# A change to a kernel

A Trainium2 kernel in raw Bass. Each change is traced through the code before it is run; then its result is given, and at the end why.

## The inputs

From the reference program:

~~~python
kernel_name = 'mk_seq_postln_d2_jaxref_r8_af72a7'
~~~

The reference program's inputs, by name, type and shape:

~~~text
L0_attn_x: float32 [2, 1024, 256]
L0_attn_Wq: float32 [256, 256]
L0_attn_bq: float32 [256]
L0_attn_Wk: float32 [256, 64]
L0_attn_bk: float32 [64]
L0_attn_Wv: float32 [256, 64]
L0_attn_bv: float32 [64]
L0_attn_Wo: float32 [256, 256]
L0_attn_bo: float32 [256]
L0_attn_alpha: float32 [16]
L0_ffn_weight: float32 [256, 256]
L0_ffn_bias: float32 [256]
L1_attn_Wq: float32 [256, 256]
L1_attn_bq: float32 [256]
L1_attn_Wk: float32 [256, 256]
L1_attn_bk: float32 [256]
L1_attn_Wv: float32 [256, 256]
L1_attn_bv: float32 [256]
L1_attn_Wo: float32 [256, 256]
L1_attn_bo: float32 [256]
L1_ffn_gate_w: float32 [8, 256]
L1_ffn_wg: float32 [8, 256, 128]
L1_ffn_wu: float32 [8, 256, 128]
L1_ffn_wd: float32 [8, 128, 256]
L1_ffn_sg: float32 [256, 256]
L1_ffn_su: float32 [256, 256]
L1_ffn_sd: float32 [256, 256]
~~~

## The kernel

This version passes the check below. Parts that the changes do not touch are left out, as marked.

~~~python
from contextlib import ExitStack
import numpy as np
import concourse.bass as bass
from concourse import mybir
F32 = mybir.dt.float32
BF16 = mybir.dt.bfloat16
I32 = mybir.dt.int32
U32 = mybir.dt.uint32
ACT = mybir.ActivationFunctionType
ALU = mybir.AluOpType
AX = mybir.AxisListType
P = 128
C = 256
T = 1024
NB = 2
TPB = T // P
CT = 4
CH = CT * P
NT = NB * TPB
NC = NT // CT
HEADS = 16
HD = 16
GH = 4
NG = HEADS // GH
NI = NB * NG
# ... lines 26 to 28 left out
KEYS_OF = {0: 1, 1: GH}
TILES = {0: 3, 1: 4}
# ... lines 31 to 33 left out
Q_PARTS = (0, 0, 0, 1, 1, 2)
K_PARTS = (0, 1, 2, 0, 1, 0)
NSLOT = len(Q_PARTS)
ROWS = NSLOT * HD
KDIM = ROWS + 3
NY = HEADS + NG
# ... lines 40 to 42 left out
class Count:
    def __init__(self, eng, sem, base=0):
        self.eng, self.sem, self.base, self.n = eng, sem, base, 0
# ... lines 46 to 48 left out
    def then(self, ins):
        self.inc(ins)
        self.eng.wait_ge(self.sem, FIRST + self.base + self.n)
def build(nc, a, out):
    ctx = ExitStack()
    with ctx:
        def sb(name, shape, dt=F32):
            return ctx.enter_context(nc.sbuf_tensor(name, shape, dt))
        def sem(name):
            return ctx.enter_context(nc.semaphore(name))
        ps = ctx.enter_context(nc.psum_tensor("ps", [P, 8, 512], F32))
# ... lines 60 to 68 left out
        vres = sb("vres", [P, NI, TPB, GH * HD])
        raw = sb("raw", [P, CH])
        vstat = sb("vstat", [P, 2, TPB, GH, 32])
# ... lines 72 to 79 left out
        b_v = sb("b_v0", [P, NG * HD])
# ... lines 81 to 83 left out
        alpha = sb("alpha", [P, NY])
        hsum = sb("hsum", [P, 12])
        hsumb = sb("hsumb", [P, 32], BF16)
        parity = sb("parity", [P, 2])
        stats = sb("stats", [P, 2, CT, 6])
# ... lines 89 to 94 stand in the diff
        norms = sb("norms", [P, NC])
        guard = sb("guard", [P, 4])
        flag = sb("flag", [P, 1], I32)
        tq = parts_mem[:, 0:6144].bitcast(BF16).rearrange("p (m t n) -> p m t n", m=3, t=2)
        tk = parts_mem[:, 6144:12288].bitcast(BF16).rearrange("p (m t n) -> p m t n", m=3, t=2)
        tk0 = parts_mem[:, 6144:9216].bitcast(BF16).rearrange("p (m t n) -> p m t n", m=3, t=1)
        spare = parts_mem[:, 9216:12288]
# ... lines 102 to 107 stand in the diff
        wd = parts_mem[:, 4096:6144].rearrange("p (e n) -> p e n", e=EXPERTS)
        sg = parts_mem[:, 6144:6656].rearrange("p (k n) -> p k n", k=2)
        su = parts_mem[:, 6656:7168].rearrange("p (k n) -> p k n", k=2)
        sd = parts_mem[:, 7168:7680].rearrange("p (k n) -> p k n", k=2)
        qT = ops_mem[:, 0:4096].bitcast(BF16).rearrange("p (b h n) -> p b h n", b=2, h=GH)
        kT = ops_mem[:, 4096:8192].bitcast(BF16).rearrange("p (b h n) -> p b h n", b=2, h=GH)
# ... lines 114 to 142 left out
        ysp = probs_mem[:, 5120:5360].bitcast(BF16).rearrange("p (b t n) -> p b t n", b=2, t=CT)
# ... lines 144 to 163 left out
        def loop_sem(name, by=FIRST):
# ... lines 165 to 167 left out
        def alone(eng):
            eng.sem_inc(s_alone, 1)
        def on(engine):
            def keep(f):
                programs[engine].append(f)
                return f
            return keep
# ... lines 175 to 200 left out
        def loaded(eng, group):
            eng.wait_ge(s_load[group], 16 * len(loads[group]))
        @on("sync")
        def _(sp):
            for group, copies in loads.items():
                for dst, src in copies:
                    sp.dma_start(dst, src).then_inc(s_load[group], 16)
# ... lines 208 to 215 left out
        class Norm:
# ... lines 217 to 220 left out
            def sum(self, banks, summed, c=None, w=None):
                c, w = self.c if c is None else c, self.w if w is None else w
                nc.vector.tensor_tensor(w, ps[:, banks:banks + 2, :].rearrange("p k (t n) -> p (k t) n", n=C),
                                        xres[:, bass.ds(c * CT, CT), :], ALU.add).then_inc(summed, 1)
# ... lines 225 to 256 left out
        def mxfp4(k, x, o, rows, buffers, between=None):
# ... lines 258 to 284 left out
        def chunks(eng, body):
# ... lines 286 to 297 left out
        def add_bias(m, layer, s_xb):
            nc.gpsimd.tensor_tensor(x_of(m), x_of(m), b_o[layer][:, None, :].to_broadcast([P, CT, C]),
                                    ALU.add).then_inc(s_xb, 1)
        def stage_y(pool, m, layer, s_proj, s_yst, s_xb):
            pool.wait_ge(s_proj, FIRST + m)
            alone(pool)
            nc.gpsimd.tensor_tensor(yst, y_of(m, 0), y_of(m, 1), ALU.add).then_inc(s_yst, 1)
# ... lines 305 to 312 left out
        class FirstChunk:
# ... lines 314 to 336 left out
            def sum(self, dve, m=0):
# ... lines 338 to 346 left out
                dve.sem_inc(self.s_proj, 1)
                dve.sem_inc(self.s_summed, 1)
            def norm(self, dve):
                self.of = Norm(dve, 0, self.s_dve_norm, first_w, 1)
                self.of.stats()
                dve.sem_inc(self.s_scale, 1)
# ... lines 353 to 355 left out
        class Gates:
# ... lines 357 to 367 left out
            def exp(self, act, m):
                act.wait_ge(self.s_shift, FIRST + m + 1)
                nc.scalar.activation(small[:, 2, 0:32], small[:, 1, 0:32], ACT.Exp).then_inc(self.s_soft, 1)
# ... lines 371 to 440 left out
            def first_xT(self, dve):
# ... lines 442 to 444 left out
                dve.sem_inc(self.s_xt_ps, 1)
                dve.wait_ge(self.s_half_xT, 2)
                dve.sem_inc(self.s_xT, 1)
                dve.wait_ge(self.s_unused, 1)
# ... lines 449 to 454 stand in the diff
        def decide(dve):
            nc.vector.tensor_reduce(guard[:, 0:1], alpha[:, 0:HEADS], AX.X, ALU.max, apply_absolute_value=True
# ... lines 457 to 459 left out
        def head():
            NTL = TILES[0]
            NU = NTL * NC
            s_yn = loop_sem("s_yn")
            s_a, s_a_read, s_rot, s_kept, s_sq = sem("s_a0"), sem("s_a_read"), sem("s_rot0"), sem("s_kept"), sem("s_sq0")
            s_n2, s_n2_read = sem("s_n2"), sem("s_n2_read")
            s_ysp, s_ynt, s_ynk = sem("s_ysp"), sem("s_ynt"), sem("s_ynk")
            s_bc, s_qn = sem("s_bc"), sem("s_qn")
# ... lines 468 to 470 left out
            A, R, S, N = 0, 2, 4, 7
            LATER = 7
            ORDER = [(m, n) for m in range(NC) for n in range(NTL + 1) if n < NTL or m < 2] + [(2, NTL), (3, NTL)]
            AT = {mn: o for o, mn in enumerate(ORDER)}
            def unit(u):
                return u // NTL, u % NTL
            def part(u, term):
                m, n = unit(u)
# ... lines 479 to 488 stand in the diff
                def room(m, n):
                    if AT[m, n] >= 2:
                        pe.wait_ge(s_a_read, AT[m, n] - 1)
                def projected(u):
                    m, n = unit(u)
                    room(m, n)
                    for kk in range(2):
                        last = nc.tensor.matmul(ps[:, A + AT[m, n] % 2, :], w0qkv[:, kk, n * P:(n + 1) * P],
                                                xT0[:, kk, m * CH:(m + 1) * CH], start=kk == 0, stop=kk == 1)
                    last.then_inc(s_a, 1)
                def values(m):
                    room(m, NTL)
                    for t in range(CT):
                        for kk in range(2):
                            last = nc.tensor.matmul(ps[:, A + AT[m, NTL] % 2, t * 64:(t + 1) * 64],
                                                    xT0[:, kk, m * CH + t * P:m * CH + (t + 1) * P],
                                                    w0qkv[:, kk, 3 * P:3 * P + 64], start=kk == 0, stop=kk == 1)
                    last.then_inc(s_a, 1)
# ... lines 507 to 511 left out
                def rotate(u):
                    pe.wait_ge(s_a_read, AT[unit(u)] + 1)
                    nc.tensor.matmul(ps[:, R + u % 2, :], perm[:, :], u_sin[:, u % 2, :], start=False, stop=True
                                     ).then_inc(s_rot, 1)
# ... lines 516 to 524 stand in the diff
                                                hsum[:, 0:8] if n < 2 else hsum[:, 8:12], start=True, stop=True)
# ... lines 526 to 532 stand in the diff
                                                   ysp[:, m % 2, t, :], identb[:, :])
                    last.then_inc(s_ynt, 1)
                def spread_factors(u):
                    m, n = unit(u)
                    pe.wait_ge(s_ynk, m + 1)
                    if u >= 3:
                        pe.wait_ge(s_rest, u - 2)
                    nc.tensor.matmul(ps[:, S + u % 3, :], spread[:, n, :], ynT[:, m % 2, :], start=True, stop=True
                                     ).then_inc(s_bc, 1)
                loaded(pe, "qkv")
                for u in range(NU):
# ... lines 544 to 555 left out
                    if u >= 2:
                        if u == 2:
                            loaded(pe, "head")
                        lengths(u - 2)
                    if u < 2 * NTL and u % NTL == NTL - 1:
                        values(u // NTL)
                rotate(NU - 1)
# ... lines 563 to 584 stand in the diff
                    nc.scalar.activation(sq0[:, u % 8, :], ps[:, R + u % 2, :], ACT.Square).then_inc(s_sq, 1)
                def keep_hi(u):
                    act.wait_ge(s_qn, u + 1)
                    nc.scalar.copy(part(u, 0), ps[:, S + u % 3, :]).then_inc(s_hi, 1)
# ... lines 589 to 594 stand in the diff
                        act.wait_ge(s_bc, NTL * (m - 1))
                    nc.scalar.copy(ynT[:, m % 2, :], turned_factors(m)).then_inc(s_ynk, 1)
                for u in range(NU):
                    if u >= LATER and (u - LATER) % NTL == 0:
                        keep_factors((u - LATER) // NTL)
                    if u >= 1:
                        keep(u - 1)
                    if u >= LATER:
                        keep_hi(u - LATER)
                    if u >= LATER + 1:
                        keep_mid(u - LATER - 1)
# ... lines 606 to 621 stand in the diff
                keep_mid(10)
                keep_mid(11)
                loaded(act, "late")
            @on("gpsimd")
            def _(pool):
                nc.gpsimd.memset(vstat[:, 0, :, :, HD:32], 1.0)
                nc.gpsimd.memset(vstat[:, 1, :, :, 0:HD], 1.0)
                nc.gpsimd.memset(rsum[:, :, :, :], 0.0)
                for u in range(NU):
# ... lines 631 to 636 stand in the diff
                def turned(u):
                    m, n = unit(u)
                    dve.wait_ge(s_a, AT[m, n] + 1)
                    dve.wait_ge(s_begun, u + 1)
                    for o, r in ((ps[:, R + u % 2, :], 0), (u_sin[:, u % 2, :], 1)):
                        last = vec.scalar_tensor_tensor(out=o, in0=ps[:, A + AT[m, n] % 2, :],
# ... lines 643 to 645 left out
                    last.then_inc(s_a_read, 1)
                def normalised(u):
                    dve.wait_ge(s_bc, u + 1)
                    dve.wait_ge(s_kept, u + 1)
                    vec.tensor_tensor(ps[:, S + u % 3, :], ps[:, S + u % 3, :], rot(u), ALU.mult).then_inc(s_qn, 1)
# ... lines 651 to 656 left out
                def values(m):
                    dve.wait_ge(s_a, AT[m, NTL] + 1)
                    dst = vres[:, m // 2 * NG:(m // 2 + 1) * NG, m % 2 * CT:(m % 2 + 1) * CT, 0:HD]
                    bias = b_v[:, :].rearrange("p (g n) -> p g n", g=NG)
                    bank = A + AT[m, NTL] % 2
                    for t in range(CT):
                        last = vec.tensor_tensor(dst[:, :, t, :],
# ... lines 664 to 679 stand in the diff
                    k = Count(dve, s_yn, m * YN_COUNT + YN_HALF)
# ... lines 681 to 695 stand in the diff
                for u in range(NU):
                    turned(u)
                    if u < 2 * NTL and u % NTL == NTL - 1:
                        if u < NTL:
                            loaded(dve, "head")
                            decide(dve)
                        values(u // NTL)
                    if u >= LATER:
# ... lines 704 to 727 stand in the diff
                less_hi(10)
# ... lines 729 to 735 stand in the diff
                yield
            return banks_free
# ... lines 738 to 749 left out
        class Operands:
            def __init__(self, layer):
                self.layer = layer
# ... lines 753 to 762 stand in the diff
                s = self.s_stacked[buf]
                sp.wait_ge(s_parts[self.layer], TILES[self.layer] * 2 * (b + 1))
                if i >= 2:
                    sp.wait_ge(self.s_scores, NEXP * (i - 1))
                for n in range(NSLOT):
                    for j in range(2):
                        sp.dma_start(qT[n * HD:n * HD + HD, buf, j::2, :],
                                     tq[32 * g + HD * j:32 * g + HD * j + HD, Q_PARTS[n], :, toks]).then_inc(s, 16)
                    if self.layer == 0:
                        sp.dma_start(kT[n * HD:n * HD + HD, buf, 0, :],
                                     tk0[32 * g:32 * g + HD, K_PARTS[n], 0, toks]).then_inc(s, 16)
                        continue
                    for j in range(2):
# ... lines 776 to 785 stand in the diff
            def no_shift(self, sp):
                for h in range(GH):
                    sp.dma_start(shiftT[32 * h:32 * h + 3, :, :],
# ... lines 789 to 797 stand in the diff
            if layer == 1:
                s_over, s_guard = sem("s_over"), sem("s_guard")
# ... lines 800 to 808 left out
            def fill(dve):
                vec = nc.vector
                dve.wait_ge(ops.s_zero, 16 * GH)
                for b in range(NB):
                    for h in range(GH):
# ... lines 814 to 821 left out
                        for r in range(NR):
                            g, t = r // TPB, r % TPB
                            dve.wait_ge(s_row, FIRST + n * NR + r + 1)
                            rows = ps[:, 2 * (r % 2):2 * (r % 2) + 2, :].rearrange("p b n -> p (b n)")
                            k.then(vec.tensor_tensor(masked, rows[:, P * t:P * t + P], tri[:, :], ALU.add))
                            o = smax[:, b * NG + g, t, h:h + 1]
                            if t == 0:
                                k.then(vec.tensor_reduce(o, masked, AX.X, ALU.max))
                                dve.sem_inc(s_read, 1)
                            else:
                                vec.tensor_reduce(rowmax[:, 0:1], masked, AX.X, ALU.max)
                                k.then(vec.tensor_reduce(rowmax[:, 1:2], rows[:, 0:P * t], AX.X, ALU.max))
                                dve.sem_inc(s_read, 1)
# ... lines 835 to 853 left out
            def _(dve):
                vec = nc.vector
                if layer == 1:
                    dve.wait_ge(s_over, 1)
                    vec.tensor_reduce(guard[0:1, 2:4], ps[0:1, 7, 0:P].rearrange("p (h n) -> p h n", h=2), AX.X, ALU.max
                                      ).then_inc(s_guard, 1)
                    dve.wait_ge(s_guard, 1)
                    vec.tensor_tensor(guard[0:1, 1:2], guard[0:1, 2:3], guard[0:1, 3:4], ALU.mult).then_inc(s_guard, 1)
                    dve.wait_ge(s_guard, 2)
                    vec.tensor_scalar(flag[0:1, :], guard[0:1, 1:2], (4.0 * BOUND) ** 2, None,
                                      ALU.is_gt).then_inc(s_flag[1], 1)
                dve.wait_ge(s_flag[layer], 1)
                large = dve.value_load(flag[0:1, 0:1], min_val=0, max_val=1)
                with dve.If(large > 0):
                    fill(dve)
                dve.sem_inc(ops.s_decided, 1)
            @on("tensor")
            def _(pe):
# ... lines 872 to 878 left out
                with pe.If(large["tensor"] > 0):
                    for b in range(NB):
                        for h in range(GH):
                            n = b * NSETS + h
                            pe.wait_ge(s_taken, FIRST + n + 1)
                            for r in range(NR):
                                g, t = r // TPB, r % TPB
                                w = P * (t + 1)
                                rows = slice(32 * g, 32 * g + 32)
# ... lines 888 to 896 left out
                    for i in range(NI):
                        pe.wait_ge(s_pad, FIRST + i + 1)
                        pe.wait_ge(s_kept, FIRST + i)
                        for t in range(TPB):
                            last = nc.tensor.transpose(ps[:, 4, :].bitcast(BF16)[:, t * P:(t + 1) * P],
                                                       pad[:, t, :, :].rearrange("p h n -> p (h n)"), identb[:, :])
                        last.then_inc(s_padT, 1)
# ... lines 904 to 910 stand in the diff
            s_av = sem(f"s_av{layer}")
            s_out_ps = sem(f"s_out_ps{layer}")
# ... lines 913 to 915 left out
            score_scale = 1.0 if layer == 0 else 0.25
            AV = 6
# ... lines 918 to 924 stand in the diff
                sp.wait_ge(ops.s_zero, 16 * GH)
# ... lines 926 to 936 stand in the diff
            def normalise(dve, i, c):
                buf = i % 2
# ... lines 939 to 941 left out
                sums = den[:, :].rearrange("p (j r) -> p j r", r=32)[:, :, HD * (1 - buf):HD * (1 - buf) + 1]
                k.then(nc.vector.reciprocal(rsum[:, buf, :, buf:buf + 1], sums))
                k.then(nc.vector.transpose(den[:, :].rearrange("p (j a r) -> p j a r", a=2, r=HD),
                                           rsum[:, buf, :, :, None].to_broadcast([P, CH // 32, 2, HD])))
                nc.vector.tensor_tensor(yT[:, i, c * CH:(c + 1) * CH], raw[:, :], den[:, :],
                                        ALU.mult).then_inc(s_y, 1)
# ... lines 948 to 956 stand in the diff
                    if layer == 0 and i == NI - 1:
# ... lines 958 to 964 stand in the diff
                        ahead.second_norm(dve, norm)
                    normalise(dve, i, 0)
# ... lines 967 to 1000 left out
            def _(pe):
                def scores(i, s):
                    c, kt = STEPS[s]
                    lo = CH - width(s)
                    buf = i % 2
# ... lines 1006 to 1017 left out
                def values_product(i, s):
                    c, kt = STEPS[s]
                    lo = P * max(kt - 4 * c, 0)
# ... lines 1021 to 1026 left out
                    for h in range(GH):
                        last = nc.tensor.matmul(ps[32 * h:32 * h + 32, AV, lo:CH],
                                                vstat[:, i % 2, kt, h if kh == GH else 0, :],
                                                probs[:, s % PRING, h, 0:CH - lo],
                                                start=kt == 0, stop=kt == 4 * c + 3)
                    if kt == 4 * c + 3:
                        last.then_inc(s_out_ps, 1)
                    else:
# ... lines 1035 to 1048 stand in the diff
                            ahead.beside(pe, i, s)
                        if gates and not more and s in FIRST_GATES:
# ... lines 1051 to 1063 left out
            def _(act):
                for i in range(NI):
                    for s, (c, kt) in enumerate(STEPS):
                        if layer == 1 and i == 0 and s == 0:
                            act.wait_ge(s_parts[1], TILES[1] * NC)
                            act.wait_ge(s_v, 2 * NC)
                        lo = P * max(kt - 4 * c, 0)
# ... lines 1071 to 1077 left out
                        for j in range(GH // TOGETHER[s]):
# ... lines 1079 to 1085 left out
                            else:
                                banks = banks[:, :, 0:CH - lo]
# ... lines 1088 to 1090 left out
            @on("gpsimd")
            def _(pool):
# ... lines 1093 to 1099 stand in the diff
                        pool.wait_ge(s_exp, i * NEXP + EXPS[s + 1])
                        alone(pool)
                        block_ = probs[:, s % PRING, :, 0:P]
                        nc.gpsimd.affine_select(out=block_, in_=block_, compare_op=ALU.is_ge, fill=0.0, base=0,
                                                pattern=[[0, GH], [1, P]], channel_multiplier=-1
                                                ).then_inc(s_mask, 1)
                        if layer == 0 and d == 3:
                            if i == 1:
                                loaded(pool, "x")
                                loaded(pool, "late")
                            if i in (1, 2, 3, 5):
# ... lines 1111 to 1117 stand in the diff
                                ahead.with_bias(pool, 0)
# ... lines 1119 to 1126 left out
                if layer == 1:
                    pool.wait_ge(first.s_half_y, NG)
                    nc.gpsimd.sem_inc(first.s_yst, 2)
            if finish:
                def stacked(sp):
                    for buf in range(2):
                        sp.wait_ge(ops.s_stacked[buf], 16 * sum(ops.count(i) for i in range(buf, NI, 2)))
# ... lines 1134 to 1139 left out
        class Ahead:
# ... lines 1141 to 1169 left out
            def stage(self, pool, m):
                dst = first_ysts[m] if m < 2 else yst
                nc.gpsimd.tensor_tensor(dst, y_of(m, 0), y_of(m, 1), ALU.add).then_inc(self.s_yst, 1)
# ... lines 1173 to 1218 left out
            def half_sum(self, dve, n, half, o, c):
                dve.wait_ge(self.s_half, 2 * n + half + 1)
                nc.vector.tensor_tensor(o[:, 2 * half:2 * half + 2, :], ps[:, 7, :].rearrange("p (t n) -> p t n", n=C),
                                        x_of(c)[:, 2 * half:2 * half + 2, :], ALU.add).then_inc(self.s_half_sum, 1)
            def sum(self, dve, m, half):
                dve.wait_ge(self.s_xb, m + 1)
                self.half_sum(dve, m, half, y_sums[m], m)
                if half:
                    dve.wait_ge(self.s_half_sum, 2 * m + 2)
                    dve.sem_inc(self.s_summed, 1)
# ... lines 1229 to 1245 left out
            def second_sum(self, dve):
# ... lines 1247 to 1252 left out
                dve.sem_inc(self.s_ffn_sum, 1)
# ... lines 1254 to 1263 left out
        def middle(ahead, bank_free, outputs_there):
            NTL = TILES[1]
# ... lines 1266 to 1270 left out
            s_a, s_turned, s_begun, s_rot = sem("s_a1"), sem("s_turned1"), sem("s_begun1"), sem("s_rot1")
# ... lines 1272 to 1275 left out
            YF, A, R, B = 0, 2, 4, 6
# ... lines 1277 to 1280 left out
            def _(pe):
# ... lines 1282 to 1308 left out
                def values(c, half):
                    pe.wait_ge(s_xT1, c + 1)
                    if c > 0:
                        pe.wait_ge(s_turned, NTL * c - 1 + half)
                    for t in range(2):
                        for kk in range(2):
                            last = nc.tensor.matmul(ps[:, A + half, t * C:(t + 1) * C],
                                                    xT1[:, kk, (2 * half + t) * P:(2 * half + t + 1) * P],
                                                    w1qkv[:, kk, 512:768], start=kk == 0, stop=kk == 1)
                    last.then_inc(s_vps, 1)
                def projected(c, n):
                    u = NTL * c + n
                    if n < 2:
                        pe.wait_ge(s_v, 2 * c + n + 1)
# ... lines 1323 to 1327 left out
                    last.then_inc(s_a, 1)
# ... lines 1329 to 1338 left out
                def lengths(c):
                    pe.wait_ge(s_sq, NTL * (c + 1))
# ... lines 1341 to 1383 left out
            def _(act):
                def turned_back(c):
# ... lines 1386 to 1388 left out
                    nc.scalar.copy(aT, ps[:, YF, :].bitcast(BF16).rearrange("p (k n) -> p k n", k=2)).then_inc(s_aT, 1)
# ... lines 1390 to 1395 left out
                def x_turned(c):
                    act.wait_ge(s_xt_ps, c + 1)
                    if c > 0:
                        act.wait_ge(s_a, NTL * c)
                    nc.scalar.copy(xT1, ps[:, B:B + 2, :]).then_inc(s_xT1, 1)
                def keep_values(c):
                    for half in range(2):
                        act.wait_ge(s_vps, 2 * c + half + 1)
                        t0 = c % 2 * CT + 2 * half
                        nc.scalar.copy(
                            vres[:, c // 2 * NG:(c // 2 + 1) * NG, t0:t0 + 2, :].rearrange("p g t n -> p t g n"),
                            ps[:, A + half, :].rearrange("p (t g n) -> p t g n", t=2, g=NG)).then_inc(s_v, 1)
                def keep_hi(c, n):
                    u = NTL * c + n
                    act.wait_ge(s_rot, u + 1)
                    nc.scalar.copy(part(c, n, 0), ps[:, R + u % 2, :]).then_inc(s_hi, 1)
                    if c > 0:
                        act.wait_ge(s_nps, c)
                    nc.scalar.activation(sq1[:, n, :], ps[:, R + u % 2, :], ACT.Square).then_inc(s_sq, 1)
                def keep_mid(c, n):
                    u = NTL * c + n
                    act.wait_ge(s_rest, u + 1)
                    nc.scalar.copy(part(c, n, 1), rest[:, u % 2, :]).then_inc(s_mid, 1)
# ... lines 1419 to 1441 left out
            def _(pool):
                def keep_lo(c, n):
                    u = NTL * c + n
                    pool.wait_ge(s_mid, u + 1)
                    nc.gpsimd.tensor_tensor(part(c, n, 2), rest[:, u % 2, :], part(c, n, 1), ALU.subtract
                                            ).then_inc(s_lo, 1)
                outputs_there(pool, 2)
                pool.wait_ge(ops[0].s_scores, NEXP * (NI - 1))
                ahead.stage(pool, 2)
                ahead.with_bias(pool, 1)
                outputs_there(pool, 3)
                for c in range(NC):
                    for n in range(NTL):
                        if c == 0 and n == 1:
                            pool.wait_ge(s_proj, 1)
                            ahead.stage(pool, 3)
                        keep_lo(c, n)
                    if c + 2 < NC:
                        ahead.with_bias(pool, c + 2)
            @on("vector")
            def _(dve):
                vec = nc.vector
                def rotated(c, n):
                    u = NTL * c + n
                    dve.wait_ge(s_a, u + 1)
# ... lines 1467 to 1483 left out
                def norms_of(c):
# ... lines 1485 to 1498 left out
                    dve.sem_inc(s_scale, 1)
# ... lines 1500 to 1519 left out
                vec.tensor_tensor(b_o[1][:, :], ps[:, YF, 0:C], b_o[1][:, :], ALU.add).then_inc(s_bo, 1)
# ... lines 1521 to 1540 left out
        def load_experts(heads_split):
            @on("sync")
            def _(sp):
                heads_split(sp)
                for dst, src in expert_weights["first"]:
                    sp.dma_start(dst, src).then_inc(s_exp_w, 16)
                for dst, src in expert_weights["second"]:
                    sp.dma_start(dst, src).then_inc(s_down_w, 16)
        def tail(first, gates_of, bank_free, outputs_there, layer=1):
# ... lines 1550 to 1559 left out
            def _(sp):
                o = out.rearrange("(t p) n -> p t n", p=P)
                with sp.Fori(0, NC - 1) as c:
                    sp.wait_ge(s_o, FIRST + c + 1)
                    sp.dma_start(o[:, bass.ds(c * CT, CT), :], obuf).then_inc(s_stored, 16)
                for half in range(2):
                    sp.wait_ge(s_o, FIRST + NC + half)
                    t = NT - CT + 2 * half
                    sp.dma_start(o[:, t:t + 2, :], obuf[:, 2 * half:2 * half + 2, :]).then_inc(s_stored, 16)
                sp.wait_ge(s_stored, 16 + 16 * (NC + 1))
            @on("gpsimd")
            def _(pool):
                outputs_there(pool)
                with pool.Fori(2, NC) as m:
                    stage_y(pool, m, layer, s_proj, s_yst, s_xb)
            @on("scalar")
            def _(act):
                def stage_x(m):
                    act.wait_ge(s_norm, FIRST + m + 1)
                    act.wait_ge(s_xt_ps, FIRST + m)
                    nc.scalar.copy(xs, x_of(m)).then_inc(s_xs, 1)
                def gates(m):
                    act.wait_ge(s_xt_ps, FIRST + m + 1)
                    nc.scalar.copy(xT, ps[:, 2:4, :]).then_inc(s_xT, 1)
                    gates_of.exp(act, m)
                def body(c, before, behind):
                    for e in range(NE):
                        act.wait_ge(s_gu, FIRST + NE * c + e + 1)
                        act.wait_ge(s_mul, FIRST + NE * c + e - 1)
                        nc.scalar.activation(silu[:, e % 2, :], ps[:, 4 + 2 * (e % 2), :], ACT.Silu
                                             ).then_inc(s_silu, 1)
                        if e == (0 if before else 1):
                            act.wait_ge(s_cwt, FIRST + c + 1)
                            nc.scalar.copy(cwT, ps[0:32, 3, 0:256].bitcast(BF16)).then_inc(s_cwT, 1)
                        if behind and e == 8:
                            stage_x(c + 1)
                    if behind:
                        gates(c + 1)
                chunks(act, body)
            @on("tensor")
            def _(pe):
# ... lines 1601 to 1666 left out
            def _(dve):
                vec = nc.vector
                def expert(c, e):
# ... lines 1670 to 1676 left out
                    if e < EXPERTS:
                        dve.wait_ge(s_sel, FIRST + EXPERTS * c + e + 1)
                        vec.tensor_tensor(hT[:, e, :], hT[:, e, :], ps[:, 2 + e % 2, :], ALU.mult).then_inc(s_h, 1)
                    else:
                        dve.sem_inc(s_h, 1)
# ... lines 1682 to 1714 left out
                for half in range(2):
                    tiles = range(2 * half, 2 * half + 2)
                    dve.wait_ge(s_last, half + 1)
                    vec.tensor_tensor(w_end[:, 2 * half:2 * half + 2, :], ps[:, half, :].rearrange("p (t n) -> p t n", n=C),
                                      xres[:, NT - CT + 2 * half:NT - CT + 2 * half + 2, :], ALU.add
                                      ).then_inc(s_last_sum, 1)
                    dve.wait_ge(s_last_sum, half + 1)
                    end = Norm(dve, NC - 1 + half, s_dve_end, w_end, 1, 1, tiles)
                    end.stats()
                    dve.wait_ge(s_stored, 16 * NC)
# ... lines 1725 to 1730 stand in the diff
        banks_free, buffer_free = middle(ahead, *last_item)
        @on("sync")
# ... lines 1733 to 1738 stand in the diff
        last_item = attention(1, ops[1], first, banks_free, buffer_free, gates, load_experts)
        tail(first, gates, *last_item)
        def start(pool):
            for s, by in starts:
                pool.sem_inc(s, by)
# ... lines 1744 to 1766 left out
    return np.ascontiguousarray(np.stack([np.cos(f), np.sin(f)], axis=1).astype(np.float32))
# ... lines 1768 to 1835 left out
~~~

## The check

Each version is built for the chip and then run in the instruction-level simulator with its race detector on. The run must end, and the outputs must be finite and agree with the reference within bounds. A version can fail by a data race, a semaphore race, a deadlock, NaN or inf, wrong values, a read of memory that it has not written, or a refusal by the build. The simulator fills memory that was never written with NaN and refuses most reads of bytes that still belong to an earlier tile. The race detector takes semaphore waits and drains, with what follows from them, as order. Queue order serves between TensorE's matmuls and transposes, except in the row-tile case below; on another engine it does not order a compute instruction's write after an earlier compute instruction's read, whatever the distance. It also counts as data races, when nothing orders them, two engines on one PSUM bank and 32-partition quadrant, reads included; two matmuls from different row tiles of one tiling mode into one bank and quadrant; and two Pool instructions in which different Q7 cores both read or both write the same 16 partitions, the cores being counted from each operand's start partition. A wait on an engine's compute instruction covers its earlier compute instructions. Most reads of SBUF or PSUM bytes last written under another tensor's name are refused, padding included.

## Change 1, to the kernel above

~~~diff
--- before.py
+++ after.py
@@ -89,6 +89,7 @@
         mean_vars = sb("mean_vars", [P, 2, CT, 2])
         norm_small = sb("norm_small", [P, 4, 2, CT])
         small = sb("small", [P, 6, 80])
+        small_mem = small[:, :, :].rearrange("p m n -> p (m n)")
         blk = sb("blk", [P, 4, 32])
         gatew = sb("gatew", [P, 2, EXPERTS])
         iota8 = sb("iota8", [P, EXPERTS])
@@ -102,6 +103,7 @@
         quant1 = spare[:, 0:1024].rearrange("p (t n) -> p t n", t=CT)
         quant2 = spare[:, 1024:2048].rearrange("p (t n) -> p t n", t=CT)
         w4a = spare[:, 2048:2304].bitcast(BF16).rearrange("p (t n) -> p t n", t=2)
+        more = spare[:, 2816:2976]
         w4raw = spare[:, 2304:2816].rearrange("p (k n) -> p k n", k=2)
         wg = parts_mem[:, 0:2048].rearrange("p (k n) -> p k n", k=2)
         wu = parts_mem[:, 2048:4096].rearrange("p (k n) -> p k n", k=2)
@@ -449,6 +451,7 @@
                 self.shift(dve, 0, 7)
         s_parts = [sem(f"s_parts{layer}") for layer in range(2)]
         s_v, s_bo = sem("s_v1"), sem("s_bo")
+        s_v0 = sem("s_v0")
         YN_COUNT, YN_HALF = 18, 11
         large = {}
         s_longest, s_flag = ([sem(f"{name}{layer}") for layer in range(2)] for name in ("s_longest", "s_flag"))
@@ -479,10 +482,10 @@
                 t, i = (tq, n) if n < 2 else (tk0, 0)
                 return t[:, term, i, m * CH:(m + 1) * CH]
             def turned_factors(m):
-                return ps[0:3 * NY, S + NTL * m % 3, 0:CH // 2].bitcast(BF16)
+                return ps[0:3 * NY, S if m < NC - 1 else N, 0:CH // 2].bitcast(BF16)
             def rot(u):
-                b, j = u // (NU // 2), u % (NU // 2)
-                o = 2048 * b + 512 * j if j < 4 else 4096 + 2048 * b + 512 * (j - 4)
+                j = u % 8
+                o = 2048 + 512 * j if j < 4 else 6144 + 512 * (j - 4)
                 return ops_mem[:, o:o + 512]
             @on("tensor")
             def _(pe):
@@ -516,9 +519,11 @@
                 def lengths(u):
                     m, n = unit(u)
                     pe.wait_ge(s_sq, u + 1)
-                    if n == 0 and m > 0:
+                    if n == 0 and 0 < m < NC - 1:
                         pe.wait_ge(s_n2_read, m)
                     lo, w = (8 * n, 8) if n < 2 else (HEADS, NG)
+                    if m == NC - 1:
+                        lo += CT * NY
                     for t in range(CT):
                         last = nc.tensor.matmul(ps[:, N, t * NY + lo:t * NY + lo + w],
                                                 sq0[:, u % 8, t * P:(t + 1) * P],
@@ -526,7 +531,7 @@
                     last.then_inc(s_n2, 1)
                 def factors(m):
                     pe.wait_ge(s_ysp, m + 1)
-                    if m > 0:
+                    if 0 < m < NC - 1:
                         pe.wait_ge(s_rest, NTL * m - 2)
                     for t in range(CT):
                         last = nc.tensor.transpose(turned_factors(m)[:, t * P:(t + 1) * P],
@@ -563,22 +568,21 @@
                 lengths(NU - 2)
                 spread_factors(5)
                 lengths(NU - 1)
-                factors(2)
-                spread_factors(6)
-                spread_factors(7)
                 values(2)
-                spread_factors(8)
                 values(3)
                 pe.wait_ge(s_flag[0], 1)
                 large["tensor"] = pe.value_load(flag[0:1, 0:1], min_val=0, max_val=1)
+                factors(2)
                 factors(3)
-                for u in range(9, NU):
+                for u in range(6, NU):
                     spread_factors(u)
                 loaded(pe, "late")
             @on("scalar")
             def _(act):
                 def keep(u):
                     act.wait_ge(s_rot, u + 1)
+                    if u >= 8:
+                        act.wait_ge(s_qn, u - 7)
                     nc.scalar.copy(rot(u), ps[:, R + u % 2, :]).then_inc(s_kept, 1)
                     if u >= 8:
                         act.wait_ge(s_n2, u - 7)
@@ -589,6 +593,11 @@
                 def keep_mid(u):
                     act.wait_ge(s_rest, u + 1)
                     nc.scalar.copy(part(u, 1), rest0[:, u % 4, :]).then_inc(s_mid, 1)
+                def keep_values(m):
+                    act.wait_ge(s_a, AT[m, NTL] + 1)
+                    nc.scalar.copy(vres[:, NG:2 * NG, m % 2 * CT:(m % 2 + 1) * CT, 0:HD].rearrange("p g t d -> p t g d"),
+                                   ps[:, A + AT[m, NTL] % 2, 0:CT * 64].rearrange("p (t g d) -> p t g d", t=CT, g=NG)
+                                   ).then_inc(s_v0, 1)
                 def keep_factors(m):
                     act.wait_ge(s_ynt, m + 1)
                     if m >= 2:
@@ -606,16 +615,18 @@
                 keep(NU - 1)
                 keep_hi(5)
                 keep_mid(4)
+                keep_mid(5)
+                keep_values(2)
+                keep_values(3)
                 keep_factors(2)
-                keep_mid(5)
+                keep_factors(3)
                 keep_hi(6)
                 keep_hi(7)
                 keep_mid(6)
                 keep_hi(8)
-                keep_factors(3)
                 keep_mid(7)
+                keep_hi(9)
                 keep_mid(8)
-                keep_hi(9)
                 keep_hi(10)
                 keep_mid(9)
                 keep_hi(11)
@@ -631,6 +642,12 @@
                     pool.wait_ge(s_mid, u + 1)
                     nc.gpsimd.tensor_tensor(part(u, 2), rest0[:, u % 4, :], part(u, 1), ALU.subtract
                                             ).then_inc(s_lo, 1)
+                pool.wait_ge(s_v0, 2)
+                loaded(pool, "head")
+                for t in range(TPB):
+                    v = vres[:, NG:2 * NG, t, 0:HD]
+                    last = nc.gpsimd.tensor_tensor(v, v, b_v[:, :].rearrange("p (g n) -> p g n", g=NG), ALU.add)
+                last.then_inc(s_v0, 1)
             @on("vector")
             def _(dve):
                 vec = nc.vector
@@ -664,16 +681,18 @@
                                                  ps[:, bank, t * 64:(t + 1) * 64].rearrange("p (g n) -> p g n", g=NG),
                                                  bias, ALU.add)
                     last.then_inc(s_a_read, 1)
-                def factors(m, half):
-                    f, y, t, r = (small[:, n, 0:CT * NY] for n in range(4))
-                    y3 = y.rearrange("p (t n) -> p t n", t=CT)
-                    r3 = r.rearrange("p (t n) -> p t n", t=CT)
+                def factors(m, half, chunks=1):
+                    tiles = chunks * CT
+                    f, y, t = (small_mem[:, 160 * n:160 * n + tiles * NY] for n in range(3))
+                    r = more[:, 0:tiles * NY]
+                    y3 = y.rearrange("p (t n) -> p t n", t=tiles)
+                    r3 = r.rearrange("p (t n) -> p t n", t=tiles)
                     if half == 0:
                         k = Count(dve, s_yn, m * YN_COUNT)
-                        dve.wait_ge(s_n2, NTL * (m + 1))
+                        dve.wait_ge(s_n2, NTL * (m + chunks))
                         alone(dve)
-                        k.then(vec.tensor_scalar(f, ps[:, N, 0:CT * NY], 1e-30, None, ALU.max))
-                        dve.sem_inc(s_n2_read, 1)
+                        k.then(vec.tensor_scalar(f, ps[:, N, 0:tiles * NY], 1e-30, None, ALU.max))
+                        dve.sem_inc(s_n2_read, chunks)
                         rsqrt(k, y, f, t)
                         assert k.n == YN_HALF, k.n
                         return
@@ -681,15 +700,15 @@
                     k.then(vec.tensor_tensor(f, f, y, ALU.mult))
                     k.then(vec.tensor_scalar(f, f, 1e-6, None, ALU.add))
                     k.then(vec.reciprocal(y, f))
-                    k.then(vec.tensor_tensor(y3, y3, alpha[:, None, :].to_broadcast([P, CT, NY]), ALU.mult))
+                    k.then(vec.tensor_tensor(y3, y3, alpha[:, None, :].to_broadcast([P, tiles, NY]), ALU.mult))
                     if m >= 2:
-                        dve.wait_ge(s_ynt, m - 1)
-                    yp = ysp[:, m % 2, :, :]
+                        dve.wait_ge(s_ynt, m)
+                    yp = ysp[:, m % 2, :, :] if chunks == 1 else ysp[:, :, :, :].rearrange("p b t n -> p (b t) n")
                     k.then(vec.tensor_copy(yp[:, :, 0:NY], y3))
                     k.then(vec.tensor_tensor(r3, y3, yp[:, :, 0:NY], ALU.subtract))
                     k.then(vec.tensor_copy(yp[:, :, NY:2 * NY], r3))
                     vec.tensor_tensor(yp[:, :, 2 * NY:3 * NY], r3, yp[:, :, NY:2 * NY], ALU.subtract
-                                      ).then_inc(s_ysp, 1)
+                                      ).then_inc(s_ysp, chunks)
                     assert k.n == YN_COUNT - YN_HALF, k.n
                 loaded(dve, "qkv")
                 loaded(dve, "rope")
@@ -704,24 +723,22 @@
                         normalised(u - LATER)
                     if u >= LATER + 1:
                         less_hi(u - LATER - 1)
-                    if u % NTL == 1 and u > NTL:
+                    if u % NTL == 1 and u > NTL and u < 3 * NTL:
                         factors(u // NTL - 1, 0)
-                    if u % NTL == 2 and u > NTL:
+                    if u % NTL == 2 and u > NTL and u < 3 * NTL:
                         factors(u // NTL - 1, 1)
                 normalised(5)
                 less_hi(4)
                 less_hi(5)
-                factors(3, 0)
+                factors(2, 0, 2)
+                factors(2, 1, 2)
                 normalised(6)
                 normalised(7)
                 less_hi(6)
-                factors(3, 1)
                 normalised(8)
                 less_hi(7)
-                values(2)
-                values(3)
+                normalised(9)
                 less_hi(8)
-                normalised(9)
                 normalised(10)
                 less_hi(9)
                 normalised(11)
@@ -729,7 +746,8 @@
                 less_hi(11)
                 loaded(dve, "late")
             def banks_free(pe):
-                pe.wait_ge(s_a_read, len(ORDER))
+                pe.wait_ge(s_a_read, len(ORDER) - 2)
+                pe.wait_ge(s_v0, 2)
                 pe.wait_ge(s_sq, NU)
                 yield
                 pe.wait_ge(s_rest, NU)
@@ -753,10 +771,31 @@
                 self.kh = KEYS_OF[layer]
                 self.s_stacked = [sem(f"s_stacked{layer}_{buf}") for buf in range(2)]
                 self.s_shifted = sem(f"s_shifted{layer}")
+                if layer == 0:
+                    self.s_early = sem("s_early")
                 self.s_zero, self.s_decided = sem(f"s_zero{layer}"), sem(f"s_decided{layer}")
                 self.s_scores = sem(f"s_scores{layer}")
             def count(self, i):
                 return 2 * NSLOT + (NSLOT if self.layer == 0 else 2 * NSLOT) + (2 if i < 2 else GH)
+            def stack_first(self, sp):
+                s = self.s_stacked[0]
+                self.rows(sp, 0)
+                for m in range(2):
+                    toks = slice(m * CH, (m + 1) * CH)
+                    sp.wait_ge(s_parts[0], TILES[0] * (m + 1))
+                    for n in range(NSLOT):
+                        for j in range(2):
+                            sp.dma_start(qT[n * HD:n * HD + HD, 0, j::2, toks],
+                                         tq[HD * j:HD * j + HD, Q_PARTS[n], :, toks]
+                                         ).then_inc((self.s_early, s)[m], 16)
+                        sp.dma_start(kT[n * HD:n * HD + HD, 0, 0, toks], tk0[0:HD, K_PARTS[n], 0, toks]
+                                     ).then_inc((self.s_early, s)[m], 16)
+            def rows(self, sp, buf):
+                s = self.s_stacked[buf]
+                sp.dma_start(qT[ROWS:KDIM, buf, :, :], a["zeros"][:, 0:GH * T].rearrange("r (h n) -> r h n", h=GH)
+                             ).then_inc(s, 16)
+                sp.dma_start(kT[ROWS:KDIM, buf, :, :], a["ones"].rearrange("r (h n) -> r h n", h=GH)
+                             ).then_inc(s, 16)
             def stack(self, sp, i):
                 b, g, buf = i // NG, i % NG, i % 2
                 toks = slice(b * T, (b + 1) * T)
@@ -776,10 +815,7 @@
                         sp.dma_start(kT[n * HD:n * HD + HD, buf, j::2, :],
                                      tk[32 * g + HD * j:32 * g + HD * j + HD, K_PARTS[n], :, toks]).then_inc(s, 16)
                 if i < 2:
-                    sp.dma_start(qT[ROWS:KDIM, buf, :, :], a["zeros"][:, 0:GH * T].rearrange("r (h n) -> r h n", h=GH)
-                                 ).then_inc(s, 16)
-                    sp.dma_start(kT[ROWS:KDIM, buf, :, :], a["ones"].rearrange("r (h n) -> r h n", h=GH)
-                                 ).then_inc(s, 16)
+                    self.rows(sp, buf)
                 else:
                     for h in range(GH):
                         sp.dma_start(qT[ROWS:KDIM, buf, h, :], shiftT[32 * h:32 * h + 3, i, :]).then_inc(s, 16)
@@ -789,9 +825,13 @@
                                  a["zeros"].rearrange("r (i n) -> r i n", i=NI)).then_inc(self.s_zero, 16)
             def shift(self, dve, i):
                 dve.wait_ge(self.s_stacked[i], 16 * self.count(i))
+                if i == 0 and self.layer == 0:
+                    self.early(dve)
                 for h in range(GH):
                     last = nc.vector.tensor_copy(qT[ROWS:KDIM, i, h, :], shiftT[32 * h:32 * h + 3, i, :])
                 last.then_inc(self.s_shifted, 1)
+            def early(self, eng):
+                eng.wait_ge(self.s_early, 16 * 3 * NSLOT)
             def there(self, pe, i):
                 pe.wait_ge(self.s_stacked[i % 2], 16 * sum(self.count(n) for n in range(i % 2, i + 1, 2)))
         def maxima(layer, ops):
@@ -904,7 +944,6 @@
                     pe.wait_ge(ops.s_shifted, 2)
         def attention(layer, ops, first, banks_free, buffer_free, gates=None, finish=None, ahead=None):
             kh = KEYS_OF[layer]
-            s_vstat = sem(f"s_vstat{layer}")
             s_scores = ops.s_scores
             s_exp = sem(f"s_exp{layer}")
             s_mask = sem(f"s_mask{layer}")
@@ -918,7 +957,10 @@
             @on("sync")
             def _(sp):
                 buffer_free(sp)
-                ops.stack(sp, 0)
+                if layer == 0:
+                    ops.stack_first(sp)
+                else:
+                    ops.stack(sp, 0)
                 sp.wait_ge(s_parts[layer], TILES[layer] * NC)
                 ops.stack(sp, 1)
                 ops.no_shift(sp)
@@ -926,11 +968,6 @@
                 sp.wait_ge(ops.s_decided, 1)
                 for i in range(2, NI):
                     ops.stack(sp, i)
-            def values(dve, i):
-                buf = i % 2
-                nc.vector.tensor_copy(vstat[:, buf, :, 0:kh, HD * buf:HD * buf + HD],
-                                      vres[:, i, :, 0:kh * HD].rearrange("p t (n d) -> p t n d", d=HD)
-                                      ).then_inc(s_vstat, 1)
             def take(dve, i, c):
                 dve.wait_ge(s_out_ps, 2 * i + c + 1)
                 nc.vector.tensor_copy(raw[:, :], ps[:, AV, :]).then_inc(s_taken, 1)
@@ -948,9 +985,6 @@
                 dve.wait_ge(s_y, 2 * i + c + 1)
             @on("vector")
             def _(dve):
-                if layer == 1:
-                    dve.wait_ge(s_v, 2 * NC)
-                values(dve, 0)
                 for i in range(NI):
                     if layer == 1 and i == NI - 2:
                         first.sum(dve)
@@ -958,7 +992,7 @@
                         norm = ahead.second_sum(dve)
                     take(dve, i, 0)
                     if i + 1 < NI:
-                        values(dve, i + 1)
+                        values(dve, layer, i + 1)
                     if i == 0:
                         dve.wait_ge(ops.s_zero, 16 * GH)
                     if layer == 0 and i == NI - 1:
@@ -1035,14 +1069,20 @@
                         last.then_inc(s_av, 1)
                 free = banks_free(pe)
                 next(free)
-                ops.there(pe, 0)
+                if layer == 0:
+                    ops.early(pe)
+                    pe.wait_ge(ops.s_stacked[0], 16 * 2)
+                else:
+                    ops.there(pe, 0)
                 scores(0, 0)
                 next(free)
                 scores(0, 1)
                 for i in range(NI):
                     more = i + 1 < NI
-                    pe.wait_ge(s_vstat, i + 1)
+                    pe.wait_ge(s_vstat[layer], i + 1)
                     for s in range(LAG, NS):
+                        if layer == 0 and i == 0 and s == 4:
+                            ops.there(pe, 0)
                         scores(i, s)
                         values_product(i, s - LAG)
                         if layer == 0:
@@ -1093,7 +1133,7 @@
                 for i in range(NI):
                     if layer == 1 and i == NI - 2:
                         pool.wait_ge(s_y, NI)
-                        pool.wait_ge(s_vstat, NI // 2)
+                        pool.wait_ge(s_vstat[layer], NI // 2)
                         for g in range(NG // 2):
                             first.stage(g, 0)
                     for d, s in enumerate(DIAG):
@@ -1111,7 +1151,7 @@
                                 ahead.add_bias((1, 2, 3, 5).index(i))
                             if i == NI // 2:
                                 pool.wait_ge(s_y, NI)
-                                pool.wait_ge(s_vstat, NI // 2)
+                                pool.wait_ge(s_vstat[layer], NI // 2)
                                 ahead.stage(pool, 0)
                                 ahead.stage(pool, 1)
                             if i == NI - 2:
@@ -1725,6 +1765,21 @@
                     end.apply(obuf).then_inc(s_o, 1)
         banks_free = head()
         ops = [Operands(layer) for layer in range(2)]
+        s_vstat = [sem(f"s_vstat{layer}") for layer in range(2)]
+        def values(dve, layer, i):
+            buf, kh = i % 2, KEYS_OF[layer]
+            if i == NI // 2:
+                dve.wait_ge(*((s_v0, 3) if layer == 0 else (s_v, 2 * NC)))
+            nc.vector.tensor_copy(vstat[:, buf, :, 0:kh, HD * buf:HD * buf + HD],
+                                  vres[:, i, :, 0:kh * HD].rearrange("p t (n d) -> p t n d", d=HD)
+                                  ).then_inc(s_vstat[layer], 1)
+        def first_values(layer):
+            @on("vector")
+            def _(dve):
+                if layer == 1:
+                    dve.wait_ge(s_v, NC)
+                values(dve, layer, 0)
+        first_values(0)
         maxima(0, ops[0])
         ahead = Ahead()
         last_item = attention(0, ops[0], None, banks_free, lambda sp: None, ahead=ahead)
@@ -1733,6 +1788,7 @@
         def _(sp):
             sp.wait_ge(ahead.s_proj, 2)
             sp.dma_start(wo[:, :, :], a["wo1"].rearrange("g p n -> p g n")).then_inc(s_wo1, 16)
+        first_values(1)
         maxima(1, ops[1])
         gates = Gates()
         first = FirstChunk(1)
~~~

### Trace

1. The diff, hunk by hunk.
   - `small_mem` is a flat [P, 480] view of `small`. `more` is `spare[:, 2816:2976]`. `s_v0` is new.
   - `turned_factors(3)` moves to bank N=7. `rot(u)` becomes a ring of 8.
   - `lengths` for m=3 adds 80 columns. `factors(m)` on PE drops a wait for m=3, and the PE tail is reordered.
   - `keep` gains a wait on `s_qn`. `keep_values` on ACT and bias adds on Pool replace DVE `values(2)` and `values(3)`.
   - DVE `factors` takes `chunks=2`. `banks_free` waits on two semaphores in place of `s_a_read` alone.
   - `stack_first`, `rows`, `early` and `s_early` are new, and layer 0's PE start waits change.
   - `values(dve, layer, i)`, `s_vstat[layer]` and `first_values` are hoisted before `maxima`.

2. Scratch space. Three views at 0, 160 and 320, each up to 160 wide, end at 480 = 6*80. `more` starts where `w4raw` ends (2816) and ends at 2976 of 3072. `tk0` ends at 9216, where `spare` starts. Both are views of existing tensors, and r is written before it is read.

3. Is bank 7 shared safely?
   - Lengths for m=2 use columns 0:80, and m=3 uses 80:160. `lengths(6)` still waits `s_n2_read` >= 2, and `lengths(9)` follows it on PE.
   - DVE reads 0:160 after `s_n2` >= 3*(2+2) = 12, when all lengths are complete.
   - `start=True` clears bits, not the m=2 data, as the Trainium skill's PSUM page states, and these are single-matmul groups.
   - `factors(3)` writes bank 7 after `s_ysp` >= 4, which follows the DVE read. ACT reads it after `s_ynt` >= 4.
   - `factors(2)` writes bank 4 after `s_rest` >= 4, so u=3 is finished there. `spread_factors(6)` waits `s_ynk` >= 3 before overwriting it.

   No collision follows from these lines.

4. The two-chunk factors. `s_ysp` rises 2 to 4, enough for both PE waits. Both `ysp` buffers are overwritten after `s_ynt` >= 2, so transposes 0 and 1 have read them. ACT `keep_factors(2)` needs `s_bc` >= 3 and `keep_factors(3)` needs 6; `spread_factors(5)` supplies the latter before `factors(2)`. Each `ynT` half is therefore free when rewritten.

5. The `rot` ring. j=0..3 gives 2048:4096 and j=4..7 gives 6144:8192, exactly buffer 1 of `qT` and `kT`. `keep(8)` waits `s_qn` >= 1, and `keep(11)` waits 4. Does this deadlock? `keep(u)` already needs `s_rot` for u, hence `turned(u)`, and `normalised(u-8)` precedes `turned(u)` on DVE. The new wait adds no cycle. Whether another view occupied 7168:8192 lies in omitted lines.

6. The V values.
   - ORDER has 16 entries. (2,3) is AT=14 and (3,3) is AT=15. PE waits `s_a_read` >= 13 and 14, and DVE supplies 12 + 2 = 14 in order.
   - ACT reads bank 0 after `s_a` >= 15 and bank 1 after 16, then raises `s_v0` to 2.
   - `banks_free` waits 14 and 2. Pool waits 2 plus the bias load, adds in SBUF over all partitions, and raises `s_v0` to 3. DVE waits 3 at i=4.
   - `values(.., 0)` reads batch 0, written by DVE at u=2 and u=5. Later `k.then` waits in `factors` cover those writes.

7. Layer 1 values. `s_v` >= 4 covers chunks 0 and 1, two halves each, which are i=0..3. At i=4 the wait is 8. The old readers of `vstat` buffer 0 finished before DVE took the last layer 0 output. This closes.

8. `stack_first` counts. `rows` issues 2 DMAs on `s_stacked[0]`. For m=0, 6*(2+1) = 18 DMAs go to `s_early`, total 288, matching `16 * 3 * NSLOT`. For m=1, 18 DMAs go to `s_stacked[0]`, total 20*16 = 320. `count(0)` = 12+6+2 = 20. `ops.there(pe, 0)` before `scores(0, 4)` waits the full 320, and DVE `shift` waits 320 and 288. Those full totals are sound.

9. What does the first PE wait stand for? The lines are `ops.early(pe)` and `pe.wait_ge(ops.s_stacked[0], 16 * 2)`. The value 32 is meant to say that the two `rows` copies have landed, because `scores(0, 0)` contracts over KDIM = 99 partitions, rows 96:99 included. The same semaphore receives the 18 copies of m=1.
   - SP issues the two row copies, waits `s_parts[0]` >= 3, issues m=0 on `s_early`, waits `s_parts[0]` >= 6, and issues m=1 on `s_stacked[0]`.
   - Does anything between them wait for the row copies? `s_parts[0]` counts the split parts, and no printed line ties it to those DMAs. No wait on `s_stacked[0]` stands on SP before m=1.
   - Does PE's wait precede m=1's issue? No: SP does not wait for PE here, and m=1 may be in flight while PE is still in the head's tail, finishing spreads up to u=11.

   So 32 can be made of one row copy plus one m=1 copy, or of partial engine increments of several.

10. Could queue order rescue this? All are issued by SP. The Trainium skill's DMA page states that completion is not FIFO per issuing engine, and warns that two DMAs in flight sharing one semaphore let a later one's engine increments fill an earlier count. `s_early` reaching 288 proves the m=0 copies. In time the rows have probably landed much earlier, so values would likely be right, yet the wait for 32 does not establish it. The old code waited the full 320 here, and later reuse of the semaphore was gated by `s_scores`.

11. Remaining places. Steps s<4 need only tokens 0:512 of q and k if they are chunk 0, which the diagonal layout suggests; the STEPS table is omitted. Source and destination shapes of the early copies match: [16, 2, 512] for q and [16, 512] for k. The wait at s==4 precedes `scores(0, 4)`.

12. Forecast. Banks, ring, counts and queue order close where printed. The wait for 32 on `s_stacked[0]`, which the m=1 increments can also satisfy, stays open on the built program. It should be reported as a semaphore race. The remaining doubt is whether the detector regards the long-finished row copies as ordered.

Verdict before the run: it fails with a semaphore race (chance of passing: 25 in 100).

### Result

The version failed with a semaphore race.

~~~text
SemaphoreRace: PE (I-11878) waits for semaphore $139 s_stacked0_0 >= 32, which can be met by SP (I-81) (incremented it to 16), SP (I-82) (incremented it to 32) and also by SP (I-119) (incremented it to 304), SP (I-120) (incremented it to 320): on hardware the wait may pass after either.
~~~

## Trying a fix

Step 9 found it: I-81 and I-82 are the two `rows` copies behind 32 on `s_stacked0_0`; I-119 and I-120 are the last m=1 copies, reaching 304 and 320. SP must order every m=1 increment after both row copies; a wait there keeps all totals.

~~~diff
--- before.py
+++ after.py
@@ -781,4 +781,5 @@
                 s = self.s_stacked[0]
                 self.rows(sp, 0)
+                sp.wait_ge(s, 16 * 2)
                 for m in range(2):
                     toks = slice(m * CH, (m + 1) * CH)
~~~

Only the two row copies have been issued on this semaphore when SP waits for 32, so the wait cannot be met otherwise or deadlock. The m=1 increments then follow the counted ones, which makes PE's wait safe. Totals 288 and 320 stay. The remaining risk is a hidden fault: the `rot` ring or the row copies issued early may meet a view of `ops_mem` in a left-out line. Chance of passing: 80 in 100.

The patched version passed the check.

The run confirms that the wait on SP closes the race with the totals 288 and 320 unchanged; the patched version was not run on a chip. The patch cures the fault and gives up an overlap: the m=0 copies, on `s_early`, now also wait for the row copies. A wait just before the m=1 copies would spare them. "SP must order" is too strong: moving the row copies onto `s_early`, with both totals adjusted, is another way. The risk in `ops_mem` was a guess at left-out lines.

## Why change 1 failed

An increment beyond a wait's count is safe when it is ordered after the wait, or after the increments that the wait counted. The DMA page of the Trainium skill gives the hardware ground for asking this of two copies from one issuing engine. Before the change PE waited for all the copies of item 0. The row copies are issued well before m=1.

The trace in hindsight. The forecast was right. Step 9 decided it, with step 10 supplying the rule, and step 9 holds; so do the counts in step 8. The result settles the doubt in step 12: the checker does not treat the earlier row copies' increments as having landed first. Step 11 rests on the omitted STEPS table and step 5 leaves an omitted view open; the patched version keeps both places unchanged and passed, which answers them for the simulator only.

To carry over. When a change waits for a partial count on a DMA semaphore, check that every copy adding to it beyond that count is issued only after the wait has passed or after the counted copies have landed, or give the early group its own semaphore and wait for its full total; issue order on one queue does not serve.
